# A change to a kernel

A Trainium2 kernel in raw Bass. Each change is traced through the code before it is run; then its result is given, and at the end why.

## The inputs

The reference program's inputs, by name, type and shape:

~~~text
x: float32 [50000, 96]
src: int32 [50000]
dst: int32 [50000]
edge_attr_4: float32 [50000, 4]
L0_gnn_W_node: float32 [96, 96]
L0_gnn_b_node: float32 [96]
L0_gnn_g_node: float32 [96]
L0_gnn_beta_node: float32 [96]
L0_gnn_W_edge: float32 [4, 96]
L0_gnn_b_edge: float32 [96]
L0_gnn_g_edge: float32 [96]
L0_gnn_beta_edge: float32 [96]
L0_gnn_W_msg: float32 [288, 96]
L0_gnn_b_msg: float32 [96]
L0_gnn_g_msg: float32 [96]
L0_gnn_beta_msg: float32 [96]
L1_gnn_W1: float32 [96, 96]
L1_gnn_b1: float32 [96]
L1_gnn_W2: float32 [96, 96]
L1_gnn_b2: float32 [96]
L1_gnn_prelu_a: float32 [96]
~~~

## The kernel

This version passes the check below. Parts that the changes do not touch are left out, as marked.

~~~python
from contextlib import ExitStack
import concourse.bass as bass
from concourse import mybir
P = 128
C = 96
R = C + 2
CNT, DST = C, C + 1
HALF = 4
COLS = HALF * P
WINDOW = 3
WIN = WINDOW * P
EPS = 1e-5
F32 = mybir.dt.float32
BF16 = mybir.dt.bfloat16
I32 = mybir.dt.int32
ALU = mybir.AluOpType
ACT = mybir.ActivationFunctionType
def rounds(eng, n, body, ahead=1):
    for it in range(min(ahead, n)):
        body(it)
    if n > ahead:
        with eng.Fori(ahead, n) as it:
            body(it)
def peeled(it):
    return isinstance(it, int)
def later(it):
    return not (peeled(it) and it == 0)
def wide(ap, n):
    return ap.unsqueeze(2).to_broadcast([ap.shape[0], ap.shape[1], n])
def rowwise(ap, k):
    return ap.unsqueeze(1).to_broadcast([ap.shape[0], k, ap.shape[1]])
def build_program(nc, n, a, out):
# ... lines 33 to 41 left out
    rows = nc.dram_tensor("rows", [area + chunks // 2 * WIN, R], F32, kind="Internal").ap()
    z_tab = [nc.dram_tensor(f"z{i}", [n_pad, C], F32, kind="Internal").ap() for i in (1, 2)]
    x1_tab = nc.dram_tensor("x1", [n_pad, C], F32, kind="Internal").ap()
    lo_tab = nc.dram_tensor("lo", [his * P, 2], I32, kind="Internal").ap()
    with ExitStack() as ctx:
        def maker(c, prefix=""):
            return lambda name, shape, dt=F32: c.enter_context(nc.sbuf_tensor(prefix + name, shape, dt))
        def semaphores(c, prefix=""):
            held = []
            def sem(name):
                held.append(c.enter_context(nc.semaphore(prefix + name)))
                return held[-1]
            c.callback(clear, held)
            return sem, lambda name: [sem(f"{name}_{i}") for i in range(2)]
# ... lines 56 to 58 left out
                def _(pool):
                    for one in held:
                        pool.sem_clear(one)
        gathered_msg = [ctx.enter_context(nc.semaphore(f"gathered_msg{i}")) for i in range(2)]
        pool_sems = {k: [ctx.enter_context(nc.semaphore(f"l{k}_{m}")) for m in ("gathered0", "gathered1", "gathered2", "rows_in")]
                     for k in (1, 2)}
        sb = maker(ctx)
        bank = [ctx.enter_context(nc.psum_tensor(f"bank{i}", [P, 512], F32)) for i in range(8)]
        iota_f = sb("iota_f", [P, P])
        part_f = sb("part_f", [P, 1])
        ident = sb("ident", [P, P])
        base = sb("base", [P, 2 * groups])
        ends_i = sb("ends_i", [P, 2, chunks], I32)
        lo_i = sb("lo_i", [1, his * P * 2], I32)
        flag_i = sb("flag_i", [1, 1], I32)
        w_node = sb("w_node", [C + 1, C])
        w1 = sb("w1", [C, C])
        w2 = sb("w2", [C, C])
        rowp = sb("rowp", [P, 6, C])
        dinv = sb("dinv", [P, chunks])
        w_res = sb("w_res", [C + 1, C])
        with ExitStack() as c1:
            sb1 = maker(c1)
            sem, pair = semaphores(c1, "m_")
            msg = sb1("msg", [P, chunks, R])
            tiles_f = sb1("tiles_f", [P, 2, chunks])
# ... lines 85 to 123 left out
            loaded = sem("loaded"); iotas = sem("iotas"); consts = sem("consts")
# ... lines 125 to 134 left out
            ps_t, ps_f, ps_p, ps_tab, ps_s = bank[0:2], bank[2:4], bank[4:6], bank[6], bank[7]
            loads = [(ends_i[:, 1, :], a["dst"]), (ints[:, 1, 0:chunks], a["dst_next"]), (ends_i[:, 0, :], a["src"]),
                     (w_edge[0:4, :], a["W_edge"]), (w_edge[4:5, :], a["b_edge"]),
                     (w_node[0:C, :], a["W_node"]), (w_node[C:C + 1, :], a["b_node"]),
                     (w_src, a["W_msg"][0:C, :]), (w_dst, a["W_msg"][C:2 * C, :]),
                     (w_ef[0:C, :], a["W_msg"][2 * C:3 * C, :]), (b_msg, a["b_msg"]),
                     (w1, a["W1"]), (w2, a["W2"]), (gb, a["gb"])]
            loads += [(rowp[:, i, :], a[k].to_broadcast([P, C])) for i, k in enumerate(("b1", "b2", "prelu"))]
            all_loaded = 16 * len(loads)
            block = c1.enter_context(nc.Block())
            when = {}
            @block.vector
            def _(dve):
                V = nc.vector
                done = [0]
                def step(ins, name=None):
                    done[0] += 1
                    ins.then_inc(steps, 1)
                    dve.wait_ge(steps, done[0])
                    if name:
                        when[name] = done[0]
# ... lines 156 to 166 left out
                step(V.memset(zeros[:], 0.0))
                step(V.tensor_copy(iota_f[:], iota_i[:]))
                step(V.tensor_scalar(ident[:], iota_f[:], part_f[:, 0:1], None, ALU.is_equal))
                step(V.tensor_copy(w_res[0:C, :], ident[0:C, 0:C]))
                step(V.tensor_scalar(before[:], iota_f[:], part_f[:, 0:1], None, ALU.is_gt))
                step(V.tensor_scalar(pairs_i[:, 0:P], iota_i[:], 1, None, ALU.arith_shift_right))
                step(V.tensor_scalar(pairs_i[:, P:], part_i[:], 1, None, ALU.arith_shift_right))
                step(V.tensor_copy(same_pair[:], pairs_i[:]))
                step(V.tensor_scalar(same_pair[:, 0:P], same_pair[:, 0:P], same_pair[:, P:P + 1], None, ALU.is_equal))
                dve.wait_ge(loaded, all_loaded)
                step(V.tensor_copy(msg[:, :, DST], ends_i[:, 1, :]))
                step(V.tensor_tensor(tiles_f[:, 0, :], ints[:, 1, 0:chunks], msg[:, :, DST], ALU.is_lt))
# ... lines 179 to 183 left out
                def edge_stats(it):
                    for s in range(2):
                        dve.wait_ge(e_relu[s], it + 1)
                        V.bn_stats(st[:, bass.ds(it * 2 + s, 1), :].rearrange("p a k -> p (a k)"),
                                   h[:, s, :]).then_inc(e_stat[s], 1)
# ... lines 189 to 203 left out
                step(V.tensor_tensor(w_ef[C:C + 1, :], ps_s[0:1, 0:C], b_msg[:], ALU.add), "w_ef")
# ... lines 205 to 281 left out
                    step(V.tensor_scalar(diag[:, i, :], ident[0:C, 0:C], sc[:, k, w:w + 1], None, ALU.mult), "diags")
                dve.wait_ge(p_rows, 1)
                step(V.tensor_copy(rowp[:, 3:6, :], ps_s[:, 0:3 * C].rearrange("p (k c) -> p k c", k=3)))
                step(V.tensor_copy(w_res[C:C + 1, :], ps_s[C:C + 1, 3 * C:4 * C]))
            @block.sync
            def _(sp):
                sp.wait_ge(iotas, 4)
                for to, of in loads:
                    sp.dma_start(to[:], of).then_inc(loaded, 16)
                sp.wait_ge(steps, when["zeros"])
                def edge_stats(it):
                    at = [it * (2 * COLS) + s * COLS if peeled(it) else sp.snap(it * (2 * COLS) + s * COLS) for s in range(2)]
                    for s in range(2):
                        if not peeled(it):
                            sp.wait_ge(ea_used[s], it)
                        sp.dma_start(ea[0:5, s, :], a["eaT"][:, bass.ds(at[s], COLS)]).then_inc(ea_in[s], 16)
                rounds(sp, groups, edge_stats)
                def messages(it):
                    at = [it * (2 * COLS) + s * COLS if peeled(it) else sp.snap(it * (2 * COLS) + s * COLS) for s in range(2)]
                    for s in range(2):
                        if peeled(it):
                            sp.wait_ge(ea_used[s], groups)
                        else:
                            sp.wait_ge(e_layer[s], it)
                        sp.dma_start(ea[0:5, s, :], a["eaT"][:, bass.ds(at[s], COLS)]).then_inc(mea_in[s], 16)
                        if not peeled(it):
                            sp.wait_ge(n_layer[s], it)
                        sp.dma_start(xc[:, s, :], a["xT"][:, bass.ds(at[s], COLS)]).then_inc(xc_in[s], 16)
                rounds(sp, groups, messages)
            @block.gpsimd
            def _(pool):
                nc.gpsimd.memset(w_edge[:], 0.0).then_inc(iotas, 1)
                nc.gpsimd.iota(iota_i[:], [[1, P]], base=0, channel_multiplier=0).then_inc(iotas, 1)
                nc.gpsimd.iota(part_i[:], [[0, 1]], base=0, channel_multiplier=1).then_inc(iotas, 1)
                nc.gpsimd.iota(base_i[:], [[COLS, 2 * groups]], base=0, channel_multiplier=0).then_inc(iotas, 1)
                pool.wait_ge(steps, when["consts"])
                def indices(it, s):
                    nc.gpsimd.tensor_copy(idx[:, s], ends_i[:, :, bass.ds(it * (2 * HALF) + s * HALF, HALF)]).then_inc(copied[s], 1)
                def gathers(it, last=False):
                    for s in range(2):
                        if later(it):
                            pool.wait_ge(turned[s], it * 2)
                        pool.wait_ge(copied[s], it + 1)
                        if not peeled(it):
                            pool.sem_inc(passed, 1)
                        for w in range(2):
                            for u in range(HALF):
                                nc.gpsimd.indirect_dma_start(
                                    g_rows[:, s, w, u, :], None, a["x"],
                                    bass.IndirectOffsetOnAxis(idx[:, s, w, u:u + 1], axis=0),
                                ).then_inc(gathered[s], 16)
                            if w == 0 and not (last and s):
                                if s or later(it):
                                    pool.wait_ge(gathered[1 - s], (it + s) * (16 * 2 * HALF))
                                    if not peeled(it):
                                        pool.sem_inc(passed, 1)
                                indices(it + s, 1 - s)
                indices(0, 0)
                rounds(pool, groups - 1, gathers)
                gathers(groups - 1, last=True)
            @block.tensor
            def _(pe):
                T = nc.tensor
                pe.wait_ge(steps, when["consts"])
                def edge_stats(it):
                    for s in range(2):
                        pe.wait_ge(ea_in[s], it * 16 + 16)
                        if not peeled(it):
                            pe.wait_ge(e_relu[s], it)
                        T.matmul(ps_f[s][0:C, :], w_edge[:], ea[:, s, :], start=True, stop=True).then_inc(ea_used[s], 1)
# ... lines 352 to 354 left out
                def messages(it):
                    first = peeled(it)
                    for s in range(2):
# ... lines 358 to 376 left out
                            pe.wait_ge(e_relu[1], groups)
                        else:
                            pe.wait_ge(n_relu[1 - s], it + s)
                        T.matmul(ps_f[1][0:C, :], w_node[:], xc[:, s, :], start=True, stop=True).then_inc(n_layer[s], 1)
                        pe.wait_ge(hot_set[s], it * 2 + 2)
                        for u in range(HALF):
                            last = T.matmul(ps_tab[:, 0:his], hot_a[:, s, u, :], hot_b[:, s, u, :],
                                            start=(first and s == 0 and u == 0), stop=False)
                        last.then_inc(counted[s], 1)
                        pe.wait_ge(src_cols[s], it + 1)
                        pe.wait_ge(dst_cols[s], it + 1)
# ... lines 388 to 464 left out
        for layer in range(3):
            with ExitStack() as c2:
                node_layer(nc, maker(c2, f"l{layer}_"), *semaphores(c2, f"l{layer}_"), c2, layer, groups, chunks,
                           a, out, rows, area, z_tab, x1_tab, bank, iota_f, part_f, ident, base, ends_i, lo_i,
                           pool_sems.get(layer), flag_i, w_node, (w1, w2), rowp, dinv, w_res)
def before(s, it, steps):
    q = s - steps
    return q % 2, it + q // 2
def node_layer(nc, sb, sem, pair, ctx, layer, groups, chunks, a, out, rows, area, z_tab, x1_tab, bank, iota_f,
               part_f, ident, base, ends_i, lo_i, pool_sems, flag_i, w_node, w_conv, rowp, dinv, w_res):
    n_pad = chunks * P
    slope, node_scale, msg_scale, msg_shift = (rowp[:, i, :] for i in range(2, 6))
    width = C if layer else C + 1
    slots = 3
    has_z = layer < 2
    has_ln = layer != 1
    turn_lag = 3 if has_ln else 2
    win = sb("win", [P, 2, 2, WINDOW, R])
    hot = sb("hot", [P, 2, 2 * WINDOW, 2, P])
    numbers = sb("numbers", [P, 2, WINDOW, 2, P])
    acc = sb("acc", [P, 2, 3, HALF, C])
    if layer == 0:
        deg = sb("deg", [P, 2, HALF])
        xc = sb("xc", [C + 1, 2, COLS])
    else:
        zr = sb("zr", [P, 2, HALF, C])
        g_rows = sb("g_rows", [P, slots, 2 * HALF, C])
        idx = sb("idx", [P, slots, 2 * HALF], I32)
    if has_ln:
        xr = sb("xr", [P, 2, HALF, C])
        ln = sb("ln", [P, 2, HALF, 6])
        mv = sb("mv", [P, 2, 6, HALF])
        inv = sb("inv", [P, 2, 3, 2 * HALF])
        lift = sb("lift", [P, 2, HALF])
        o_rows = sb("o_rows", [P, 2, HALF, C])
    if has_z:
# ... lines 501 to 504 left out
    first_node = sb("first_node", [P, 1])
    win_in = pair("win_in")
    z_in, res_in, xc_in = pair("z_in"), pair("res_in"), pair("xc_in")
    hot_set, summed, own, own_x, shifts = (pair(k) for k in ("hot_set", "summed", "own", "own_x", "shifts"))
    own_relu, own_scaled, own_set = pair("own_relu"), pair("own_scaled"), pair("own_set")
    y1, y2, y3, y4, deg_set, deg_used, y_set = (pair(k) for k in ("y1", "y2", "y3", "y4", "deg_set", "deg_used", "y_set"))
    ln_set, mv_set, var_set, inv_set, roots = (pair(k) for k in ("ln_set", "mv_set", "var_set", "inv_set", "roots"))
    lifted, o_set, turned, cols_set, z_ps, z_set = (pair(k) for k in ("lifted", "o_set", "turned", "cols_set", "z_ps", "z_set"))
    o_out, z_st, dinv_set = pair("o_out"), pair("z_st"), pair("dinv_set")
    idx_set = [sem(f"idx_set{i}") for i in range(slots)]
    passed, numbered = sem("passed"), sem("numbered")
    big_in, big_hot, big_sum, big_acc, big_zero, big_key, big_out = (
        sem(k) for k in ("big_in", "big_hot", "big_sum", "big_acc", "big_zero", "big_key", "big_out"))
    if layer:
        gathered, rows_in = pool_sems[0:slots], pool_sems[slots]
    ps_a, ps_h, ps_y, ps_t, ps_z = bank[0:2], bank[2:4], bank[4:6], bank[6], bank[7]
    z_of = z_tab[layer - 1] if layer else None
    z_to = z_tab[layer] if has_z else None
    block = ctx.enter_context(nc.Block())
    def tiles_of(table, at):
        return table[bass.ds(at, COLS), :].rearrange("(j p t) c -> p j (t c)", p=P, t=2)
    def by_pair(rows_of):
        return rows_of.rearrange("p (j t) c -> p j (t c)", t=2)
    def tile(s, k):
        return k * (2 * HALF) + s * HALF
    def exists(half):
        return not peeled(half[1]) or 0 <= half[1] < groups
    def all_steps(eng, step, snapped=False):
        def both(it):
            for s in range(2):
                step(s, it)
        rounds(eng, groups, both, ahead=3)
        for h in range(turn_lag):
            step(h % 2, groups + h // 2)
    if layer:
        @block.gpsimd
        def _(pool):
            def indices(it, s):
                nc.gpsimd.tensor_copy(idx[:, s], ends_i[:, 0, bass.ds(it * (slots * 2 * HALF) + s * 2 * HALF, 2 * HALF)]).then_inc(idx_set[s], 1)
# ... lines 544 to 563 left out
            def three(it):
                for s in range(slots):
                    group(it, s)
# ... lines 567 to 572 left out
    else:
        @block.gpsimd
        def _(pool):
            def own_rows(s, k):
                A = acc[:, s]
                pool.wait_ge(own_relu[s], k + 1)
                if later(k):
                    pool.wait_ge(y_set[s], k)
                nc.gpsimd.tensor_tensor(A[:, 1], A[:, 0], rowwise(node_scale, HALF), ALU.mult).then_inc(own_scaled[s], 1)
                pool.wait_ge(deg_set[s], k + 1)
                nc.gpsimd.tensor_tensor(xr[:, s], wide(deg[:, s], C), rowwise(msg_shift, HALF), ALU.mult).then_inc(shifts[s], 1)
                pool.wait_ge(own_scaled[s], k + 1)
                pool.wait_ge(shifts[s], k + 1)
                nc.gpsimd.tensor_tensor(A[:, 1], A[:, 1], xr[:, s], ALU.add).then_inc(own_set[s], 1)
            def both(it):
                for s in range(2):
                    own_rows(s, it)
            rounds(pool, groups, both)
# ... lines 591 to 635 left out
    def _(dve):
        V = nc.vector
# ... lines 638 to 640 left out
        for w in range(1, WINDOW):
            V.tensor_copy(numbers[:, 0, w], numbers[:, 0, 0]).then_inc(numbered, 1)
        for w in range(WINDOW):
            V.tensor_scalar(numbers[:, 1, w], numbers[:, 0, 0], 2.0 * P, None, ALU.add).then_inc(numbered, 1)
        dve.wait_ge(numbered, 2 * WINDOW + 1)
        flag = dve.value_load(flag_i[0:1, 0:1], min_val=0, max_val=1)
        with dve.If(flag == 1):
            every = hot[:].rearrange("p s w t m -> p (s w t m)")[:, 0:4 * HALF * P].rearrange("p (u t m) -> p u t m", t=2, m=P)
            V.memset(sums[:], 0.0).then_inc(big_zero, 1)
# ... lines 650 to 674 left out
        def one_hots(s, it):
# ... lines 676 to 678 left out
            V.scalar_tensor_tensor(hot[:, s].rearrange("p w t m -> p w (t m)"),
                                   wide(win[:, s, :, :, DST].rearrange("p j w -> p (j w)"), 2 * P),
                                   base[:, bass.ds(it * 2 + s, 1)], numbers[:].rearrange("p j w t m -> p (j w) (t m)"),
                                   ALU.subtract, ALU.is_equal).then_inc(hot_set[s], 1)
        def norm_statistics(s, it, y, width):
            for u in range(HALF):
                V.bn_stats(ln[:, s, u], y[:, u]).then_inc(ln_set[s], 1)
            dve.wait_ge(ln_set[s], it * HALF + HALF)
            V.tensor_tensor(mv[:, s, 0], ln[:, s, :, 1], ln[:, s, :, 4], ALU.add).then_inc(mv_set[s], 1)
            V.tensor_tensor(mv[:, s, 1], ln[:, s, :, 1], ln[:, s, :, 4], ALU.subtract).then_inc(mv_set[s], 1)
            V.tensor_tensor(mv[:, s, 3], ln[:, s, :, 2], ln[:, s, :, 5], ALU.add).then_inc(mv_set[s], 1)
            dve.wait_ge(mv_set[s], it * 5 + 3)
            V.tensor_tensor(mv[:, s, 2], mv[:, s, 1], mv[:, s, 1], ALU.mult).then_inc(mv_set[s], 1)
            V.tensor_scalar(mv[:, s, 5], mv[:, s, 0], 0.5, None, ALU.mult).then_inc(mv_set[s], 1)
            dve.wait_ge(mv_set[s], it * 5 + 5)
            V.scalar_tensor_tensor(mv[:, s, 4], mv[:, s, 2], C / 4, mv[:, s, 3], ALU.mult, ALU.add).then_inc(var_set[s], 1)
            dve.wait_ge(var_set[s], it * 2 + 1)
            V.tensor_scalar(inv[:, s, 0, 0:HALF], mv[:, s, 4], 1.0 / C, EPS, ALU.mult, ALU.add).then_inc(var_set[s], 1)
            dve.wait_ge(var_set[s], it * 2 + 2)
            V.reciprocal(inv[:, s, 1, 0:width], inv[:, s, 0, 0:width]).then_inc(inv_set[s], 1)
        def norm_shift(s, k):
            dve.wait_ge(roots[s], k + 1)
            if layer == 0:
                V.tensor_copy(dinv[:, bass.ds(tile(s, k), HALF)], inv[:, s, 2, HALF:2 * HALF]).then_inc(dinv_set[s], 1)
            V.scalar_tensor_tensor(lift[:, s], mv[:, s, 5], -1.0, inv[:, s, 2, 0:HALF], ALU.mult, ALU.mult).then_inc(lifted[s], 1)
        def nodes_0(s, k):
            A = acc[:, s]
            four = lambda bank, n: bank[s][:, 0:HALF * n].rearrange("p (t c) -> p t c", t=HALF)
            dve.wait_ge(deg_set[s], k + 1)
            V.tensor_scalar(inv[:, s, 0, HALF:2 * HALF], deg[:, s], 1.0, None, ALU.add).then_inc(deg_used[s], 1)
            if later(k):
                dve.wait_ge(o_set[s], k * HALF)
            V.tensor_tensor(A[:, 2], four(ps_a, C + 1)[:, :, 0:C], rowwise(msg_scale, HALF), ALU.mult).then_inc(y1[s], 1)
            dve.wait_ge(own_x[s], k + 1)
            dve.wait_ge(y1[s], k + 1)
            V.tensor_tensor(A[:, 2], four(ps_y, C), A[:, 2], ALU.add).then_inc(y2[s], 1)
            dve.wait_ge(own_set[s], k + 1)
            dve.wait_ge(y2[s], k + 1)
            V.tensor_tensor(A[:, 2], A[:, 2], A[:, 1], ALU.add).then_inc(y_set[s], 1)
            dve.wait_ge(y_set[s], k + 1)
            dve.wait_ge(deg_used[s], k + 1)
            norm_statistics(s, k, A[:, 2], 2 * HALF)
        def nodes_12(s, k):
            A = acc[:, s]
            dve.wait_ge(y1[s], k * HALF + HALF)
            V.tensor_tensor(A[:, 0], A[:, 0], rowwise(rowp[:, layer - 1, :], HALF), ALU.add).then_inc(y2[s], 1)
            if layer == 2 and later(k):
                dve.wait_ge(o_set[s], k * HALF)
            dve.wait_ge(y2[s], k + 1)
            V.scalar_tensor_tensor(A[:, 1], A[:, 0], 0.0, rowwise(slope, HALF), ALU.min, ALU.mult).then_inc(y3[s], 1)
            if layer == 1 and later(k):
                dve.wait_ge(turned[s], k)
            dve.wait_ge(y3[s], k + 1)
            V.scalar_tensor_tensor(A[:, 2], A[:, 0], 0.0, A[:, 1], ALU.max, ALU.add).then_inc(y4[s], 1)
            if layer == 2:
                dve.wait_ge(res_in[s], k * 16 + 16)
                dve.wait_ge(y4[s], k + 1)
                V.tensor_tensor(A[:, 1], A[:, 2], xr[:, s], ALU.add).then_inc(y_set[s], 1)
                dve.wait_ge(y_set[s], k + 1)
                norm_statistics(s, k, A[:, 1], HALF)
        def step(s, it):
            here, one, two = ((s, it) if j == 0 else before(s, it, j) for j in range(3))
            if exists(here):
                one_hots(*here)
            if has_ln and exists(two):
                norm_shift(*two)
            if exists(one):
                (nodes_12 if layer else nodes_0)(*one)
        all_steps(dve, step)
    @block.tensor
    def _(pe):
        T = nc.tensor
# ... lines 751 to 761 left out
        def turn(s, k):
            of = acc[:, s, 2] if layer else o_rows[:, s]
            pe.wait_ge(y4[s] if layer else o_set[s], k + 1 if layer else k * HALF + HALF)
            if s:
                pe.wait_ge(cols_set[0], k + 1)
            elif later(k):
                pe.wait_ge(cols_set[1], k)
            for u in range(HALF):
                last = T.transpose(ps_t[0:C, u * P:(u + 1) * P], of[:, u, :], ident[:])
            last.then_inc(turned[s], 1)
# ... lines 772 to 780 left out
        def sum_edges(s, k):
            pe.wait_ge(hot_set[s], k + 1)
            if later(k):
                pe.wait_ge(y1[s], k * HALF if layer else k)
                if layer == 0:
                    pe.wait_ge(deg_set[s], k)
            if layer:
                pe.wait_ge(z_in[s], k * 16 + 16)
            for u in range(HALF):
                to = ps_a[s][:, u * width:(u + 1) * width]
                for w in range(WINDOW):
                    last = T.matmul(to, hot[:, s, u // 2 * WINDOW + w, u % 2, :], win[:, s, u // 2, w, 0:width],
                                    start=(w == 0), stop=(layer == 0 and w == WINDOW - 1))
                if layer:
                    last = T.matmul(to, ident[:], zr[:, s, u, :], start=False, stop=True)
            last.then_inc(summed[s], 1)
        def own_features(s, k):
            pe.wait_ge(xc_in[s], k * 16 + 16)
            if later(k):
                pe.wait_ge(own_relu[s], k)
            for u in range(HALF):
                T.matmul(ps_h[s][:, u * C:(u + 1) * C], xc[:, s, u // 2 * 2 * P + u % 2:(u // 2 + 1) * 2 * P:2], w_node[:], start=True, stop=True).then_inc(own[s], 1)
            if later(k):
                pe.wait_ge(y2[s], k)
            for u in range(HALF):
                last = T.matmul(ps_y[s][:, u * C:(u + 1) * C], xc[:, s, u // 2 * 2 * P + u % 2:(u // 2 + 1) * 2 * P:2], w_res[:], start=True, stop=True)
            last.then_inc(own_x[s], 1)
        def step(s, it):
            here, old = (s, it), before(s, it, turn_lag)
            if exists(here):
                if layer == 0:
                    own_features(*here)
                sum_edges(*here)
            if has_z and exists(old):
                turn(*old)
            if has_z and exists(old):
                product(*old)
        all_steps(pe, step)
    @block.scalar
    def _(act):
        def own_features(s, k):
            act.wait_ge(own[s], k * HALF + HALF)
            if later(k):
                act.wait_ge(own_scaled[s], k)
            nc.scalar.activation(acc[:, s, 0], ps_h[s][:, 0:HALF * C].rearrange("p (t c) -> p t c", t=HALF), ACT.Relu).then_inc(own_relu[s], 1)
        def sums_out(s, k):
            act.wait_ge(summed[s], k + 1)
            if layer == 0:
                if later(k):
                    act.wait_ge(shifts[s], k)
                    act.wait_ge(deg_used[s], k)
                nc.scalar.copy(deg[:, s], ps_a[s][:, 0:HALF * (C + 1)].rearrange("p (t c) -> p t c", t=HALF)[:, :, C]).then_inc(deg_set[s], 1)
                return
            if later(k):
                act.wait_ge(y4[s], k)
            for u in range(HALF):
                nc.scalar.activation(acc[:, s, 0, u], ps_a[s][:, u * C:(u + 1) * C], ACT.Copy,
                                     scale=dinv[:, bass.ds(tile(s, k) + u, 1)]).then_inc(y1[s], 1)
        def square_roots(s, k):
            act.wait_ge(inv_set[s], k + 1)
            if layer == 0 and later(k):
                act.wait_ge(dinv_set[s], k)
            if later(k):
                act.wait_ge(lifted[s], k)
            width = HALF if layer else 2 * HALF
            nc.scalar.activation(inv[:, s, 2, 0:width], inv[:, s, 1, 0:width], ACT.Sqrt).then_inc(roots[s], 1)
        def norm(s, k):
            act.wait_ge(lifted[s], k + 1)
            if later(k):
                act.wait_ge(o_out[s], k * 16)
                if layer == 0:
                    act.wait_ge(turned[s], k)
            for u in range(HALF):
                nc.scalar.activation(o_rows[:, s, u], acc[:, s, 1 if layer else 2, u], ACT.Identity,
                                     bias=lift[:, s, u:u + 1], scale=inv[:, s, 2, u:u + 1]).then_inc(o_set[s], 1)
            act.wait_ge(o_set[s], k * HALF + HALF)
            act.dma_start(tiles_of(out if layer else x1_tab, k * (2 * COLS) + s * COLS), by_pair(o_rows[:, s])).then_inc(o_out[s], 16)
        def columns(s, k):
            act.wait_ge(turned[s], k + 1)
            if s:
                act.wait_ge(z_ps[0], k + 1)
            elif later(k):
                act.wait_ge(z_ps[1], k)
            nc.scalar.copy(o_cols[:], ps_t[0:C, :]).then_inc(cols_set[s], 1)
        def next_rows(s, k):
# ... lines 866 to 870 left out
            for u in range(HALF):
                nc.scalar.activation(z_out[:, s, u], ps_z[:, u * C:(u + 1) * C], ACT.Copy,
                                     scale=dinv[:, bass.ds(tile(s, k) + u, 1)]).then_inc(z_set[s], 1)
            act.wait_ge(z_set[s], k * HALF + HALF)
            act.dma_start(tiles_of(z_to, k * (2 * COLS) + s * COLS), by_pair(z_out[:, s])).then_inc(z_st[s], 16)
        def step(s, it):
            here, one, two, old = (s, it), before(s, it, 1), before(s, it, 2), before(s, it, turn_lag)
            if exists(here):
                if layer == 0:
                    own_features(*here)
                sums_out(*here)
            if has_z and exists(old):
                columns(*old)
            if has_ln and exists(one):
                square_roots(*one)
            if has_ln and exists(two):
                norm(*two)
            if has_z and exists(old):
                next_rows(*old)
        all_steps(act, step)
        for s in range(2):
            if has_ln:
                act.wait_ge(o_out[s], 16 * groups)
            if has_z:
                act.wait_ge(z_st[s], 16 * groups)
_SHAPE_ROWS = 2 * COLS
# ... lines 897 to 909 left out
    one = np.ones((1, n_pad), np.float32)
# ... lines 911 to 922 left out
def kernel(**inputs):
# ... lines 924 to 927 left out
    args = {k: nc.dram_tensor(f"in_{k}", v.shape, mybir.dt.from_np(v.dtype), kind="ExternalInput").ap()
            for k, v in arrays.items()}
    out = nc.dram_tensor("out_0", (n_pad, C), F32, kind="ExternalOutput").ap()
# ... lines 931 to 934 left out
~~~

## The check

Each version is built for the chip and then run in the instruction-level simulator with its race detector on. The run must end, and the outputs must be finite and agree with the reference within bounds. A version can fail by a data race, a semaphore race, a deadlock, NaN or inf, wrong values, a read of memory that it has not written, or a refusal by the build. The simulator fills memory that was never written with NaN and refuses most reads of bytes that still belong to an earlier tile.

## Change 1, to the kernel above

~~~diff
--- before.py
+++ after.py
@@ -71,12 +71,11 @@
         ends_i = sb("ends_i", [P, 2, chunks], I32)
         lo_i = sb("lo_i", [1, his * P * 2], I32)
         flag_i = sb("flag_i", [1, 1], I32)
-        w_node = sb("w_node", [C + 1, C])
+        w_node = sb("w_node", [C + 1, 2, C])
         w1 = sb("w1", [C, C])
         w2 = sb("w2", [C, C])
         rowp = sb("rowp", [P, 6, C])
         dinv = sb("dinv", [P, chunks])
-        w_res = sb("w_res", [C + 1, C])
         with ExitStack() as c1:
             sb1 = maker(c1)
             sem, pair = semaphores(c1, "m_")
@@ -135,10 +134,10 @@
             ps_t, ps_f, ps_p, ps_tab, ps_s = bank[0:2], bank[2:4], bank[4:6], bank[6], bank[7]
             loads = [(ends_i[:, 1, :], a["dst"]), (ints[:, 1, 0:chunks], a["dst_next"]), (ends_i[:, 0, :], a["src"]),
                      (w_edge[0:4, :], a["W_edge"]), (w_edge[4:5, :], a["b_edge"]),
-                     (w_node[0:C, :], a["W_node"]), (w_node[C:C + 1, :], a["b_node"]),
-                     (w_src, a["W_msg"][0:C, :]), (w_dst, a["W_msg"][C:2 * C, :]),
-                     (w_ef[0:C, :], a["W_msg"][2 * C:3 * C, :]), (b_msg, a["b_msg"]),
-                     (w1, a["W1"]), (w2, a["W2"]), (gb, a["gb"])]
+                     (w_node[0:C, 0, :], a["W_node"]), (w_node[C:C + 1, 0, :], a["b_node"]),
+                     (w_src[:], a["W_msg"][0:C, :]), (w_dst[:], a["W_msg"][C:2 * C, :]),
+                     (w_ef[0:C, :], a["W_msg"][2 * C:3 * C, :]), (b_msg[:], a["b_msg"]),
+                     (w1[:], a["W1"]), (w2[:], a["W2"]), (gb[:], a["gb"])]
             loads += [(rowp[:, i, :], a[k].to_broadcast([P, C])) for i, k in enumerate(("b1", "b2", "prelu"))]
             all_loaded = 16 * len(loads)
             block = c1.enter_context(nc.Block())
@@ -167,7 +166,7 @@
                 step(V.memset(zeros[:], 0.0))
                 step(V.tensor_copy(iota_f[:], iota_i[:]))
                 step(V.tensor_scalar(ident[:], iota_f[:], part_f[:, 0:1], None, ALU.is_equal))
-                step(V.tensor_copy(w_res[0:C, :], ident[0:C, 0:C]))
+                step(V.tensor_copy(w_node[0:C, 1, :], ident[0:C, 0:C]))
                 step(V.tensor_scalar(before[:], iota_f[:], part_f[:, 0:1], None, ALU.is_gt))
                 step(V.tensor_scalar(pairs_i[:, 0:P], iota_i[:], 1, None, ALU.arith_shift_right))
                 step(V.tensor_scalar(pairs_i[:, P:], part_i[:], 1, None, ALU.arith_shift_right))
@@ -282,12 +281,12 @@
                     step(V.tensor_scalar(diag[:, i, :], ident[0:C, 0:C], sc[:, k, w:w + 1], None, ALU.mult), "diags")
                 dve.wait_ge(p_rows, 1)
                 step(V.tensor_copy(rowp[:, 3:6, :], ps_s[:, 0:3 * C].rearrange("p (k c) -> p k c", k=3)))
-                step(V.tensor_copy(w_res[C:C + 1, :], ps_s[C:C + 1, 3 * C:4 * C]))
+                step(V.tensor_copy(w_node[C:C + 1, 1, :], ps_s[C:C + 1, 3 * C:4 * C]))
             @block.sync
             def _(sp):
                 sp.wait_ge(iotas, 4)
                 for to, of in loads:
-                    sp.dma_start(to[:], of).then_inc(loaded, 16)
+                    sp.dma_start(to, of).then_inc(loaded, 16)
                 sp.wait_ge(steps, when["zeros"])
                 def edge_stats(it):
                     at = [it * (2 * COLS) + s * COLS if peeled(it) else sp.snap(it * (2 * COLS) + s * COLS) for s in range(2)]
@@ -377,7 +376,7 @@
                             pe.wait_ge(e_relu[1], groups)
                         else:
                             pe.wait_ge(n_relu[1 - s], it + s)
-                        T.matmul(ps_f[1][0:C, :], w_node[:], xc[:, s, :], start=True, stop=True).then_inc(n_layer[s], 1)
+                        T.matmul(ps_f[1][0:C, :], w_node[:, 0, :], xc[:, s, :], start=True, stop=True).then_inc(n_layer[s], 1)
                         pe.wait_ge(hot_set[s], it * 2 + 2)
                         for u in range(HALF):
                             last = T.matmul(ps_tab[:, 0:his], hot_a[:, s, u, :], hot_b[:, s, u, :],
@@ -466,19 +465,20 @@
             with ExitStack() as c2:
                 node_layer(nc, maker(c2, f"l{layer}_"), *semaphores(c2, f"l{layer}_"), c2, layer, groups, chunks,
                            a, out, rows, area, z_tab, x1_tab, bank, iota_f, part_f, ident, base, ends_i, lo_i,
-                           pool_sems.get(layer), flag_i, w_node, (w1, w2), rowp, dinv, w_res)
+                           pool_sems.get(layer), flag_i, w_node, (w1, w2), rowp, dinv)
 def before(s, it, steps):
     q = s - steps
     return q % 2, it + q // 2
 def node_layer(nc, sb, sem, pair, ctx, layer, groups, chunks, a, out, rows, area, z_tab, x1_tab, bank, iota_f,
-               part_f, ident, base, ends_i, lo_i, pool_sems, flag_i, w_node, w_conv, rowp, dinv, w_res):
+               part_f, ident, base, ends_i, lo_i, pool_sems, flag_i, w_node, w_conv, rowp, dinv):
     n_pad = chunks * P
     slope, node_scale, msg_scale, msg_shift = (rowp[:, i, :] for i in range(2, 6))
     width = C if layer else C + 1
     slots = 3
     has_z = layer < 2
     has_ln = layer != 1
-    turn_lag = 3 if has_ln else 2
+    turn_lag = 4 if has_ln else 2
+    last_lag = 4 if layer == 0 else 3 if has_ln else 2
     win = sb("win", [P, 2, 2, WINDOW, R])
     hot = sb("hot", [P, 2, 2 * WINDOW, 2, P])
     numbers = sb("numbers", [P, 2, WINDOW, 2, P])
@@ -493,8 +493,10 @@
     if has_ln:
         xr = sb("xr", [P, 2, HALF, C])
         ln = sb("ln", [P, 2, HALF, 6])
-        mv = sb("mv", [P, 2, 6, HALF])
-        inv = sb("inv", [P, 2, 3, 2 * HALF])
+        mv = sb("mv", [P, 2, 5, HALF])
+        dev = sb("dev", [P, 2, 2, HALF])
+        inv = sb("inv", [P, 2, HALF])
+        offsets = sb("offsets", [P, 2])
         lift = sb("lift", [P, 2, HALF])
         o_rows = sb("o_rows", [P, 2, HALF, C])
     if has_z:
@@ -505,10 +507,11 @@
     first_node = sb("first_node", [P, 1])
     win_in = pair("win_in")
     z_in, res_in, xc_in = pair("z_in"), pair("res_in"), pair("xc_in")
-    hot_set, summed, own, own_x, shifts = (pair(k) for k in ("hot_set", "summed", "own", "own_x", "shifts"))
+    hot_set, summed, own_x, shifts = (pair(k) for k in ("hot_set", "summed", "own_x", "shifts"))
     own_relu, own_scaled, own_set = pair("own_relu"), pair("own_scaled"), pair("own_set")
-    y1, y2, y3, y4, deg_set, deg_used, y_set = (pair(k) for k in ("y1", "y2", "y3", "y4", "deg_set", "deg_used", "y_set"))
-    ln_set, mv_set, var_set, inv_set, roots = (pair(k) for k in ("ln_set", "mv_set", "var_set", "inv_set", "roots"))
+    y1, y2, y3, y4, deg_set, y_set = (pair(k) for k in ("y1", "y2", "y3", "y4", "deg_set", "y_set"))
+    ln_set, mv_set, var_set, roots = (pair(k) for k in ("ln_set", "mv_set", "var_set", "roots"))
+    deg_root, rstd_set = pair("deg_root"), pair("rstd_set")
     lifted, o_set, turned, cols_set, z_ps, z_set = (pair(k) for k in ("lifted", "o_set", "turned", "cols_set", "z_ps", "z_set"))
     o_out, z_st, dinv_set = pair("o_out"), pair("z_st"), pair("dinv_set")
     idx_set = [sem(f"idx_set{i}") for i in range(slots)]
@@ -517,7 +520,7 @@
         sem(k) for k in ("big_in", "big_hot", "big_sum", "big_acc", "big_zero", "big_key", "big_out"))
     if layer:
         gathered, rows_in = pool_sems[0:slots], pool_sems[slots]
-    ps_a, ps_h, ps_y, ps_t, ps_z = bank[0:2], bank[2:4], bank[4:6], bank[6], bank[7]
+    ps_a, ps_own, ps_t, ps_z = bank[0:2], (bank[2:4], bank[4:6]), bank[6], bank[7]
     z_of = z_tab[layer - 1] if layer else None
     z_to = z_tab[layer] if has_z else None
     block = ctx.enter_context(nc.Block())
@@ -525,6 +528,8 @@
         return table[bass.ds(at, COLS), :].rearrange("(j p t) c -> p j (t c)", p=P, t=2)
     def by_pair(rows_of):
         return rows_of.rearrange("p (j t) c -> p j (t c)", t=2)
+    def own_part(s, j, part):
+        return ps_own[j][s][:, 0:4 * C].rearrange("p (t k c) -> p t k c", t=2, k=2)[:, :, part, :]
     def tile(s, k):
         return k * (2 * HALF) + s * HALF
     def exists(half):
@@ -534,7 +539,7 @@
             for s in range(2):
                 step(s, it)
         rounds(eng, groups, both, ahead=3)
-        for h in range(turn_lag):
+        for h in range(last_lag):
             step(h % 2, groups + h // 2)
     if layer:
         @block.gpsimd
@@ -575,7 +580,7 @@
         def _(pool):
             def own_rows(s, k):
                 A = acc[:, s]
-                pool.wait_ge(own_relu[s], k + 1)
+                pool.wait_ge(own_relu[s], k * 2 + 2)
                 if later(k):
                     pool.wait_ge(y_set[s], k)
                 nc.gpsimd.tensor_tensor(A[:, 1], A[:, 0], rowwise(node_scale, HALF), ALU.mult).then_inc(own_scaled[s], 1)
@@ -643,6 +648,9 @@
         for w in range(WINDOW):
             V.tensor_scalar(numbers[:, 1, w], numbers[:, 0, 0], 2.0 * P, None, ALU.add).then_inc(numbered, 1)
         dve.wait_ge(numbered, 2 * WINDOW + 1)
+        if has_ln:
+            V.memset(offsets[:, 0:1], EPS).then_inc(numbered, 1)
+            V.memset(offsets[:, 1:2], 1.0).then_inc(numbered, 1)
         flag = dve.value_load(flag_i[0:1, 0:1], min_val=0, max_val=1)
         with dve.If(flag == 1):
             every = hot[:].rearrange("p s w t m -> p (s w t m)")[:, 0:4 * HALF * P].rearrange("p (u t m) -> p u t m", t=2, m=P)
@@ -680,70 +688,85 @@
                                    wide(win[:, s, :, :, DST].rearrange("p j w -> p (j w)"), 2 * P),
                                    base[:, bass.ds(it * 2 + s, 1)], numbers[:].rearrange("p j w t m -> p (j w) (t m)"),
                                    ALU.subtract, ALU.is_equal).then_inc(hot_set[s], 1)
-        def norm_statistics(s, it, y, width):
+        def norm_1(s, k):
+            dve.wait_ge(ln_set[s], k * HALF + HALF)
+            V.tensor_tensor(mv[:, s, 0], ln[:, s, :, 1], ln[:, s, :, 4], ALU.add).then_inc(mv_set[s], 1)
+            V.tensor_tensor(mv[:, s, 1], ln[:, s, :, 1], ln[:, s, :, 4], ALU.subtract).then_inc(mv_set[s], 1)
+            V.tensor_tensor(mv[:, s, 2], ln[:, s, :, 2], ln[:, s, :, 5], ALU.add).then_inc(mv_set[s], 1)
+        def norm_2(s, k):
+            dve.wait_ge(mv_set[s], k * 4 + 3)
+            V.scalar_tensor_tensor(mv[:, s, 3], mv[:, s, 1], 0.25, mv[:, s, 1], ALU.mult, ALU.mult).then_inc(mv_set[s], 1)
+        def norm_3(s, k):
+            if later(k):
+                dve.wait_ge(roots[s], k)
+            dve.wait_ge(mv_set[s], k * 4 + 4)
+            V.scalar_tensor_tensor(mv[:, s, 4], mv[:, s, 2], 1.0 / C, mv[:, s, 3], ALU.mult, ALU.add).then_inc(var_set[s], 1)
+        def norm_4(s, k):
+            if later(k):
+                dve.wait_ge(o_set[s], k * HALF)
+            dve.wait_ge(roots[s], k + 1)
+            V.reciprocal(inv[:, s], dev[:, s, 0]).then_inc(rstd_set[s], 1)
+            if layer == 0:
+                dve.wait_ge(deg_root[s], k + 1)
+                V.reciprocal(dinv[:, bass.ds(tile(s, k), HALF)], dev[:, s, 1]).then_inc(dinv_set[s], 1)
+        def norm_5(s, k):
+            dve.wait_ge(rstd_set[s], k + 1)
+            V.scalar_tensor_tensor(lift[:, s], mv[:, s, 0], -0.5, inv[:, s], ALU.mult, ALU.mult).then_inc(lifted[s], 1)
+        def statistics(s, k, y):
+            dve.wait_ge(y_set[s], k + 1)
             for u in range(HALF):
                 V.bn_stats(ln[:, s, u], y[:, u]).then_inc(ln_set[s], 1)
-            dve.wait_ge(ln_set[s], it * HALF + HALF)
-            V.tensor_tensor(mv[:, s, 0], ln[:, s, :, 1], ln[:, s, :, 4], ALU.add).then_inc(mv_set[s], 1)
-            V.tensor_tensor(mv[:, s, 1], ln[:, s, :, 1], ln[:, s, :, 4], ALU.subtract).then_inc(mv_set[s], 1)
-            V.tensor_tensor(mv[:, s, 3], ln[:, s, :, 2], ln[:, s, :, 5], ALU.add).then_inc(mv_set[s], 1)
-            dve.wait_ge(mv_set[s], it * 5 + 3)
-            V.tensor_tensor(mv[:, s, 2], mv[:, s, 1], mv[:, s, 1], ALU.mult).then_inc(mv_set[s], 1)
-            V.tensor_scalar(mv[:, s, 5], mv[:, s, 0], 0.5, None, ALU.mult).then_inc(mv_set[s], 1)
-            dve.wait_ge(mv_set[s], it * 5 + 5)
-            V.scalar_tensor_tensor(mv[:, s, 4], mv[:, s, 2], C / 4, mv[:, s, 3], ALU.mult, ALU.add).then_inc(var_set[s], 1)
-            dve.wait_ge(var_set[s], it * 2 + 1)
-            V.tensor_scalar(inv[:, s, 0, 0:HALF], mv[:, s, 4], 1.0 / C, EPS, ALU.mult, ALU.add).then_inc(var_set[s], 1)
-            dve.wait_ge(var_set[s], it * 2 + 2)
-            V.reciprocal(inv[:, s, 1, 0:width], inv[:, s, 0, 0:width]).then_inc(inv_set[s], 1)
-        def norm_shift(s, k):
-            dve.wait_ge(roots[s], k + 1)
-            if layer == 0:
-                V.tensor_copy(dinv[:, bass.ds(tile(s, k), HALF)], inv[:, s, 2, HALF:2 * HALF]).then_inc(dinv_set[s], 1)
-            V.scalar_tensor_tensor(lift[:, s], mv[:, s, 5], -1.0, inv[:, s, 2, 0:HALF], ALU.mult, ALU.mult).then_inc(lifted[s], 1)
         def nodes_0(s, k):
             A = acc[:, s]
-            four = lambda bank, n: bank[s][:, 0:HALF * n].rearrange("p (t c) -> p t c", t=HALF)
-            dve.wait_ge(deg_set[s], k + 1)
-            V.tensor_scalar(inv[:, s, 0, HALF:2 * HALF], deg[:, s], 1.0, None, ALU.add).then_inc(deg_used[s], 1)
-            if later(k):
-                dve.wait_ge(o_set[s], k * HALF)
-            V.tensor_tensor(A[:, 2], four(ps_a, C + 1)[:, :, 0:C], rowwise(msg_scale, HALF), ALU.mult).then_inc(y1[s], 1)
-            dve.wait_ge(own_x[s], k + 1)
-            dve.wait_ge(y1[s], k + 1)
-            V.tensor_tensor(A[:, 2], four(ps_y, C), A[:, 2], ALU.add).then_inc(y2[s], 1)
-            dve.wait_ge(own_set[s], k + 1)
-            dve.wait_ge(y2[s], k + 1)
-            V.tensor_tensor(A[:, 2], A[:, 2], A[:, 1], ALU.add).then_inc(y_set[s], 1)
-            dve.wait_ge(y_set[s], k + 1)
-            dve.wait_ge(deg_used[s], k + 1)
-            norm_statistics(s, k, A[:, 2], 2 * HALF)
+            def one():
+                if later(k):
+                    dve.wait_ge(o_set[s], k * HALF)
+                dve.wait_ge(summed[s], k + 1)
+                V.tensor_tensor(A[:, 2], ps_a[s][:, 0:HALF * (C + 1)].rearrange("p (t c) -> p t c", t=HALF)[:, :, 0:C],
+                                rowwise(msg_scale, HALF), ALU.mult).then_inc(y1[s], 1)
+            def two():
+                dve.wait_ge(own_x[s], k + 1)
+                dve.wait_ge(y1[s], k + 1)
+                for j in range(2):
+                    V.tensor_tensor(A[:, 2, 2 * j:2 * j + 2], own_part(s, j, 1), A[:, 2, 2 * j:2 * j + 2], ALU.add).then_inc(y2[s], 1)
+            def three():
+                dve.wait_ge(own_set[s], k + 1)
+                dve.wait_ge(y2[s], k * 2 + 2)
+                V.tensor_tensor(A[:, 2], A[:, 2], A[:, 1], ALU.add).then_inc(y_set[s], 1)
+            return one, two, three, lambda: statistics(s, k, A[:, 2])
         def nodes_12(s, k):
             A = acc[:, s]
-            dve.wait_ge(y1[s], k * HALF + HALF)
-            V.tensor_tensor(A[:, 0], A[:, 0], rowwise(rowp[:, layer - 1, :], HALF), ALU.add).then_inc(y2[s], 1)
-            if layer == 2 and later(k):
-                dve.wait_ge(o_set[s], k * HALF)
-            dve.wait_ge(y2[s], k + 1)
-            V.scalar_tensor_tensor(A[:, 1], A[:, 0], 0.0, rowwise(slope, HALF), ALU.min, ALU.mult).then_inc(y3[s], 1)
-            if layer == 1 and later(k):
-                dve.wait_ge(turned[s], k)
-            dve.wait_ge(y3[s], k + 1)
-            V.scalar_tensor_tensor(A[:, 2], A[:, 0], 0.0, A[:, 1], ALU.max, ALU.add).then_inc(y4[s], 1)
-            if layer == 2:
-                dve.wait_ge(res_in[s], k * 16 + 16)
-                dve.wait_ge(y4[s], k + 1)
-                V.tensor_tensor(A[:, 1], A[:, 2], xr[:, s], ALU.add).then_inc(y_set[s], 1)
-                dve.wait_ge(y_set[s], k + 1)
-                norm_statistics(s, k, A[:, 1], HALF)
+            def one():
+                dve.wait_ge(y1[s], k * HALF + HALF)
+                V.tensor_tensor(A[:, 0], A[:, 0], rowwise(rowp[:, layer - 1, :], HALF), ALU.add).then_inc(y2[s], 1)
+            def two():
+                if layer == 2 and later(k):
+                    dve.wait_ge(o_set[s], k * HALF)
+                dve.wait_ge(y2[s], k + 1)
+                V.scalar_tensor_tensor(A[:, 1], A[:, 0], 0.0, rowwise(slope, HALF), ALU.min, ALU.mult).then_inc(y3[s], 1)
+            def three():
+                if layer == 1 and later(k):
+                    dve.wait_ge(turned[s], k)
+                dve.wait_ge(y3[s], k + 1)
+                V.scalar_tensor_tensor(A[:, 2], A[:, 0], 0.0, A[:, 1], ALU.max, ALU.add).then_inc(y4[s], 1)
+            def four():
+                if layer == 2:
+                    dve.wait_ge(res_in[s], k * 16 + 16)
+                    dve.wait_ge(y4[s], k + 1)
+                    V.tensor_tensor(A[:, 1], A[:, 2], xr[:, s], ALU.add).then_inc(y_set[s], 1)
+                    statistics(s, k, A[:, 1])
+            return one, two, three, four
         def step(s, it):
             here, one, two = ((s, it) if j == 0 else before(s, it, j) for j in range(3))
             if exists(here):
                 one_hots(*here)
-            if has_ln and exists(two):
-                norm_shift(*two)
-            if exists(one):
-                (nodes_12 if layer else nodes_0)(*one)
+            values = (nodes_12 if layer else nodes_0)(*one) if exists(one) else ()
+            norms = (norm_1, norm_2, norm_3, norm_4, norm_5) if has_ln and exists(two) else ()
+            for j in range(5):
+                if j < len(norms):
+                    norms[j](*two)
+                if j < len(values):
+                    values[j]()
         all_steps(dve, step)
     @block.tensor
     def _(pe):
@@ -786,49 +809,46 @@
                     pe.wait_ge(deg_set[s], k)
             if layer:
                 pe.wait_ge(z_in[s], k * 16 + 16)
+                T.matmul(ps_a[s][:, 0:HALF * C], ident[:], zr[:, s].rearrange("p t c -> p (t c)"), start=True, stop=False)
             for u in range(HALF):
-                to = ps_a[s][:, u * width:(u + 1) * width]
                 for w in range(WINDOW):
-                    last = T.matmul(to, hot[:, s, u // 2 * WINDOW + w, u % 2, :], win[:, s, u // 2, w, 0:width],
-                                    start=(w == 0), stop=(layer == 0 and w == WINDOW - 1))
-                if layer:
-                    last = T.matmul(to, ident[:], zr[:, s, u, :], start=False, stop=True)
+                    last = T.matmul(ps_a[s][:, u * width:(u + 1) * width], hot[:, s, u // 2 * WINDOW + w, u % 2, :],
+                                    win[:, s, u // 2, w, 0:width], start=(layer == 0 and w == 0), stop=(w == WINDOW - 1))
             last.then_inc(summed[s], 1)
         def own_features(s, k):
             pe.wait_ge(xc_in[s], k * 16 + 16)
             if later(k):
-                pe.wait_ge(own_relu[s], k)
+                pe.wait_ge(own_relu[s], k * 2)
+                pe.wait_ge(y2[s], k * 2)
             for u in range(HALF):
-                T.matmul(ps_h[s][:, u * C:(u + 1) * C], xc[:, s, u // 2 * 2 * P + u % 2:(u // 2 + 1) * 2 * P:2], w_node[:], start=True, stop=True).then_inc(own[s], 1)
-            if later(k):
-                pe.wait_ge(y2[s], k)
-            for u in range(HALF):
-                last = T.matmul(ps_y[s][:, u * C:(u + 1) * C], xc[:, s, u // 2 * 2 * P + u % 2:(u // 2 + 1) * 2 * P:2], w_res[:], start=True, stop=True)
+                to = ps_own[u // 2][s][:, (u % 2) * 2 * C:(u % 2 + 1) * 2 * C]
+                last = T.matmul(to, xc[:, s, u // 2 * 2 * P + u % 2:(u // 2 + 1) * 2 * P:2],
+                                w_node[:].rearrange("p k c -> p (k c)"), start=True, stop=True)
             last.then_inc(own_x[s], 1)
         def step(s, it):
             here, old = (s, it), before(s, it, turn_lag)
+            if has_z and exists(old):
+                turn(*old)
             if exists(here):
                 if layer == 0:
                     own_features(*here)
                 sum_edges(*here)
-            if has_z and exists(old):
-                turn(*old)
             if has_z and exists(old):
                 product(*old)
         all_steps(pe, step)
     @block.scalar
     def _(act):
         def own_features(s, k):
-            act.wait_ge(own[s], k * HALF + HALF)
+            act.wait_ge(own_x[s], k + 1)
             if later(k):
                 act.wait_ge(own_scaled[s], k)
-            nc.scalar.activation(acc[:, s, 0], ps_h[s][:, 0:HALF * C].rearrange("p (t c) -> p t c", t=HALF), ACT.Relu).then_inc(own_relu[s], 1)
+            for j in range(2):
+                nc.scalar.activation(acc[:, s, 0, 2 * j:2 * j + 2], own_part(s, j, 0), ACT.Relu).then_inc(own_relu[s], 1)
         def sums_out(s, k):
             act.wait_ge(summed[s], k + 1)
             if layer == 0:
                 if later(k):
                     act.wait_ge(shifts[s], k)
-                    act.wait_ge(deg_used[s], k)
                 nc.scalar.copy(deg[:, s], ps_a[s][:, 0:HALF * (C + 1)].rearrange("p (t c) -> p t c", t=HALF)[:, :, C]).then_inc(deg_set[s], 1)
                 return
             if later(k):
@@ -837,13 +857,15 @@
                 nc.scalar.activation(acc[:, s, 0, u], ps_a[s][:, u * C:(u + 1) * C], ACT.Copy,
                                      scale=dinv[:, bass.ds(tile(s, k) + u, 1)]).then_inc(y1[s], 1)
         def square_roots(s, k):
-            act.wait_ge(inv_set[s], k + 1)
-            if layer == 0 and later(k):
+            act.wait_ge(var_set[s], k + 1)
+            if later(k):
+                act.wait_ge(rstd_set[s], k)
+            nc.scalar.activation(dev[:, s, 0], mv[:, s, 4], ACT.Sqrt, bias=offsets[:, 0:1]).then_inc(roots[s], 1)
+        def degree_roots(s, k):
+            act.wait_ge(deg_set[s], k + 1)
+            if later(k):
                 act.wait_ge(dinv_set[s], k)
-            if later(k):
-                act.wait_ge(lifted[s], k)
-            width = HALF if layer else 2 * HALF
-            nc.scalar.activation(inv[:, s, 2, 0:width], inv[:, s, 1, 0:width], ACT.Sqrt).then_inc(roots[s], 1)
+            nc.scalar.activation(dev[:, s, 1], deg[:, s], ACT.Sqrt, bias=offsets[:, 1:2]).then_inc(deg_root[s], 1)
         def norm(s, k):
             act.wait_ge(lifted[s], k + 1)
             if later(k):
@@ -852,7 +874,7 @@
                     act.wait_ge(turned[s], k)
             for u in range(HALF):
                 nc.scalar.activation(o_rows[:, s, u], acc[:, s, 1 if layer else 2, u], ACT.Identity,
-                                     bias=lift[:, s, u:u + 1], scale=inv[:, s, 2, u:u + 1]).then_inc(o_set[s], 1)
+                                     bias=lift[:, s, u:u + 1], scale=inv[:, s, u:u + 1]).then_inc(o_set[s], 1)
             act.wait_ge(o_set[s], k * HALF + HALF)
             act.dma_start(tiles_of(out if layer else x1_tab, k * (2 * COLS) + s * COLS), by_pair(o_rows[:, s])).then_inc(o_out[s], 16)
         def columns(s, k):
@@ -874,19 +896,23 @@
             act.wait_ge(z_set[s], k * HALF + HALF)
             act.dma_start(tiles_of(z_to, k * (2 * COLS) + s * COLS), by_pair(z_out[:, s])).then_inc(z_st[s], 16)
         def step(s, it):
-            here, one, two, old = (s, it), before(s, it, 1), before(s, it, 2), before(s, it, turn_lag)
+            here, one, two, three, old = (s, it), *(before(s, it, j) for j in (1, 2, 3, turn_lag))
+            if has_z and exists(old):
+                columns(*old)
+            if has_ln and exists(three):
+                norm(*three)
             if exists(here):
                 if layer == 0:
                     own_features(*here)
                 sums_out(*here)
-            if has_z and exists(old):
-                columns(*old)
-            if has_ln and exists(one):
-                square_roots(*one)
+            if layer == 0 and exists(one):
+                degree_roots(*one)
             if has_ln and exists(two):
-                norm(*two)
+                square_roots(*two)
             if has_z and exists(old):
                 next_rows(*old)
+        if has_ln:
+            act.wait_ge(numbered, 2 * WINDOW + 3)
         all_steps(act, step)
         for s in range(2):
             if has_ln:
~~~

### Trace

1. Hunks in diff order.
- `w_node` becomes `[C + 1, 2, C]` and absorbs `w_res`. `loads` name sub-slices, `sp.dma_start(to, of)` drops `[:]`, and the messages matmul uses `w_node[:, 0, :]`.
- `turn_lag` is 4 (layers 0, 2) or 2 (layer 1). `last_lag` is 4, 2, 3 for layers 0, 1, 2.
- `mv` has 5 rows; `dev`, `inv [P,2,HALF]` and `offsets` are new. `own`, `deg_used` and `inv_set` go; `deg_root` and `rstd_set` come.
- `ps_own` is banks 2,3 and 4,5, with `own_part` splitting each bank's columns. `own_relu` and layer 0's `y2` now count two per half.
- DVE: `offsets` memsets, `norm_1`..`norm_5` interleaved with value stages.
- PE: `zr` added by one 384-column matmul, merged own matmul, `turn` first. ACT: `degree_roots`, lag-2 `square_roots`, lag-3 `norm`, new order.

2. Who writes `w_node` under its new name? Part 0 rows 0..95 and row 96 come by DMA. Part 1 rows 0..95 come from `ident`, and row 96 from `ps_s[C:C + 1, 3 * C:4 * C]`, start partition 96 on both sides. The flattened moving operand is 97 x 192, contiguous, into 192 PSUM columns. The stationary slice `w_node[:, 0, :]` is 97 x 96. Every printed entry of `loads` is now a slice, so dropping `[:]` is harmless.

3. Does the drain run far enough? Let half h = 2*it + s. In layer 0 the last half is 2g-1 and its turn is at step 2g+3, which is tail h=3; `range(4)` reaches it. In layer 2 `norm` at lag 3 ends at tail h=2, and `range(3)` reaches it. Layer 1 needs lag 2 and has it. In the peeled part, `before(0, 2, 4)` gives (0, 0), while it=1 gives -1 and `exists` rejects it. The loop starts at it=3, so its symbolic halves are at least it-2 = 1.

4. Are the counts right? `own_relu`: half (s,0) gives 2, and Pool waits `k * 2 + 2` = 2; PE before k=1 waits 2. Layer 0 `y2`: `three` waits 2 at k=0, and PE waits `k * 2` = 2 at k=1. `mv_set`: three from `norm_1`, one from `norm_2`; waits 3, 4, then 7, 8. `numbered`: 2*3+1 = 7, two memsets make 9, and ACT waits `2 * WINDOW + 3` = 9. That ACT wait covers the writes of `offsets` before either Sqrt bias reads it.

5. Could the new order deadlock in layer 0? Take step i.
- PE `turn(i-4)` waits `o_set` from ACT `norm(i-4)`, at ACT step i-1. That waits `lifted(i-4)` from DVE step i-2.
- In DVE step i-2, `norm_4(i-4)` waits `roots(i-4)`, from ACT step i-2, which waits `var_set(i-4)` set by `norm_3` one stage earlier on DVE.
- DVE `one(i-3)` there waits `o_set` of half i-5, which ACT step i-2 issues before its `own_features`.
- `three(i-3)` waits `own_set(i-3)`; Pool needs `own_relu` and `deg_set` from ACT step i-3.
- ACT `columns(i-4)` waits for `turn`, now first in PE step i. `next_rows(i-4)` is last in ACT step i and waits for `product`, behind `sum_edges(i)`, which needs `hot_set(i)` from the head of DVE step i.
Each edge points to an earlier step or earlier stage, so no cycle appears on the printed lines. Part of `product` and `next_rows` is left out.

6. Layers 1 and 2. Layer 1 `turn(h)` at PE step h+2 waits `y4(h)` from DVE step h+1, and `three(h+2)` at DVE step h+3 waits `turned(h)`. Layer 2 `two(h+2)` at DVE step h+3 waits `o_set(h)`; ACT issues that norm ahead of `sums_out` in step h+3. No cycle.

7. Are the small buffers protected? `mv[:, s, 4]` is rewritten after `roots >= k`; `dev[:, s, 0]` after `rstd_set >= k`; `dev[:, s, 1]` after `dinv_set >= k`. `inv` and `lift` are rewritten after `o_set >= k*HALF`. `mv[:, s, 0]`, read by `norm_5(h)`, is rewritten by `norm_1(h+2)`, after a value stage has waited `o_set(h)`, itself after `lifted(h)`. `ln` is rewritten after `mv_set` was seen.

8. What went with `deg_used`? ACT `sums_out(h+2)` overwrites `deg[s]` with only the `shifts` wait, while ACT `degree_roots(h)` reads it one step earlier. At h = 0 no semaphore covers that read. Both are ScalarE instructions, read first and write second, and the Trainium skill's PSUM page calls the ScalarE queue strict FIFO. The later write therefore sits behind the read; a detector demanding a semaphore for this order would object.

9. PSUM sharing. Formerly DVE waited `deg_set` before reading `ps_a`; now `one` waits `summed[s] >= k + 1`, as does ACT's `nc.scalar.copy(deg...)`. Are the two reads of bank s ordered? For k >= 1, `one(h)` also waits `o_set` of h-2, from ACT step h+1, behind `sums_out(h)` of step h on a FIFO engine. For k = 0 that wait is skipped: halves 0 and 1 let both engines read bank 0 or 1 on one increment. The same holds for `own_part(s, j, 1)` on DVE against `own_part(s, j, 0)` on ACT in banks 2..5, since `two` waits `own_x` and `y1`, neither ordered after `own_relu`.

10. Weight of step 9. The PSUM page states that ScalarE read with VectorE read of one bank and quadrant collides on silicon. The bytes are only read, so memory contents do not depend on the order. Whether the simulator's detector counts a read against a read is not settled by the printed code. PE's later writes do wait: `y1` and `deg_set` for `ps_a`, `own_relu` and `y2` for `ps_own`.

11. Arithmetic. Old variance: (C/4*d² + M)/C + EPS. New: M/C + 0.25*d², with EPS as the Sqrt bias; equal. `lift` is -0.5*sum*inv, as before. `dinv` is 1/sqrt(deg + 1), as before.
In `sum_edges` the 384-column matmul has `start=True`, clears the bank once and sets its columns; the windows then add with start=False. Layer 0 keeps start on w==0, each column group finishing before the next clears bits. The two own matmuls in one bank do not accumulate across the second clear.

12. Does `dinv` reach `next_rows` in time? `degree_roots(i-2)` at ACT step i-1 waits `dinv_set` of half i-4, before `next_rows(i-4)`. In the tail, `norm` waits `lifted`, issued on DVE behind the `dinv` reciprocal; part of `next_rows` is left out.

13. Weighing. Counts, lags, writers and values close. The open points are the k=0 shared-bank reads of step 9, and less so the `deg` reuse of step 8. The riskiest access is DVE's read of `ps_a` on `summed`; PE's overwrite of it is closed by `pe.wait_ge(y1[s], k * HALF if layer else k)` and the `deg_set` wait. A pass is forecast, with a bank conflict as the main alternative.

Verdict before the run: it passes the check (chance of passing: 60 in 100).

### Result

The version failed with a data race.

~~~text
PsumBankConflict: PSUM bank conflict (core 0): Activation READ(bank0) and the earlier DVE READ(bank0) both use PSUM bank 0, partitions 0-31, and nothing orders them: the earlier instruction is DVE instruction #689 and engine Activation is only synchronized with DVE instructions through #687.
Prior Instruction I-1438 : DVE TensorTensor wait:S[l0_summed_0]>=1 out=[dt.float32@l0_acc_set+768:[[2304, 128], [1, 384]]] in=[dt.float32@bank0_set:[[512, 128], [97, 4], [1, 96]], dt.float32@rowp_set+384:[[576, 128], [0, 4], [1, 96]]] op=AluOpType.mult  update:S[l0_y1_0]++1
Current Instruction I-2094 : ACT TensorCopy wait:S[l0_summed_0]>=1 out=[dt.float32@l0_deg_set:[[8, 128], [1, 4]]] in=[dt.float32@bank0_set+96:[[512, 128], [97, 4]]]  update:S[l0_deg_set_0]++1
Prior Instruction Traceback:
  File 
~~~

## Trying a fix

Step 9 found it: `l0_summed_0` released DVE #689 (I-1438) and ACT I-2094 onto bank0. DVE must wait `deg_set` there, and `own_relu` before banks 2 to 5. Step 8's `deg` reader also lost its release with `deg_used`; `deg_root` supplies it. The traceback is cut.

~~~diff
--- before.py
+++ after.py
@@ -722,9 +722,10 @@
                 if later(k):
                     dve.wait_ge(o_set[s], k * HALF)
-                dve.wait_ge(summed[s], k + 1)
+                dve.wait_ge(deg_set[s], k + 1)
                 V.tensor_tensor(A[:, 2], ps_a[s][:, 0:HALF * (C + 1)].rearrange("p (t c) -> p t c", t=HALF)[:, :, 0:C],
                                 rowwise(msg_scale, HALF), ALU.mult).then_inc(y1[s], 1)
             def two():
                 dve.wait_ge(own_x[s], k + 1)
+                dve.wait_ge(own_relu[s], k * 2 + 2)
                 dve.wait_ge(y1[s], k + 1)
                 for j in range(2):
@@ -850,4 +851,5 @@
                 if later(k):
                     act.wait_ge(shifts[s], k)
+                    act.wait_ge(deg_root[s], k)
                 nc.scalar.copy(deg[:, s], ps_a[s][:, 0:HALF * (C + 1)].rearrange("p (t c) -> p t c", t=HALF)[:, :, C]).then_inc(deg_set[s], 1)
                 return
~~~

The DVE reads of banks 0 to 5 now follow the ACT reads of the same half, and PE already waits for both readers before it rewrites. `own_relu` rises by two per half, hence `k * 2 + 2`. All new waits look at ACT instructions at least one step older, so no cycle arises. The remaining risk is a second fault hidden behind the first, possibly in left-out lines such as those of `next_rows`. Chance of passing: 80 in 100.

The patched version stopped with an error in the simulator.

~~~text
RuntimeError: I-3376: start=False matmul into bank0 outside an open accumulation group in that PSUM bank (none started, already stopped, or the data belongs to another group): missing start=True?
~~~

### A second try, on top of the first

The bank conflict no longer shows; another fault that it hid does. The message names I-3376, a `start=False` matmul into bank0, but no layer; layers 1 and 2 of `sum_edges` fit it. There the change opens one group with the 384-column `ident` matmul, `start=True, stop=False`. For u = 0 the windows add with `start=False`, and w = 2 carries `stop=True` from `stop=(w == WINDOW - 1)`, which closes the bank's only group. For u = 1, w = 0 adds with `start=False` to a closed group. Earlier each u opened and closed its own group. The repair must stop once, at u = 3, w = 2, in these layers; layer 0 opens a group per u and keeps its four stops. A new start per u would overwrite the `zr` rows.

~~~diff
--- before.py
+++ after.py
@@ -815,5 +815,6 @@
                 for w in range(WINDOW):
                     last = T.matmul(ps_a[s][:, u * width:(u + 1) * width], hot[:, s, u // 2 * WINDOW + w, u % 2, :],
-                                    win[:, s, u // 2, w, 0:width], start=(layer == 0 and w == 0), stop=(w == WINDOW - 1))
+                                    win[:, s, u // 2, w, 0:width], start=(layer == 0 and w == 0),
+                                    stop=(w == WINDOW - 1 and (layer == 0 or u == HALF - 1)))
             last.then_inc(summed[s], 1)
         def own_features(s, k):
~~~

One start and one stop now enclose the thirteen matmuls of a half in layers 1 and 2, and the reader waits for `summed`, raised by the last of them. Values do not change, since the stop flag moves no data. The risk is that the simulator ties a group to the columns of one matmul: then the 96-column adds inside the 384-column group, or its single 96-column stop, would be refused. The message speaks of the bank, so a pass is likelier. Chance of passing: 80 in 100.

The patched version passed the check.

The run confirms both mends together, though not on a chip: the `deg_set` wait cures the read conflict, and the single stop satisfies the simulator's group check. DVE's multiply of a half can no longer overlap ACT's degree copy. "DVE must wait `deg_set` there, and `own_relu`" says too much: `deg_set` already sits behind `own_features` in ACT's FIFO. Nor did "Step 8's `deg` reader" lose a release: `deg_used` guarded DVE's read of `deg`, which the change removed, while `degree_roots` is a new reader on ACT itself. The `own_relu` and `deg_root` waits were not tested alone.

## Why change 1 failed

The Trainium skill's PSUM page decides the first fault: two engines may not use one bank and quadrant at once, reads against reads included. Before the change, `dve.wait_ge(deg_set[s], k + 1)` at the head of `nodes_0` held the DVE read back, and `ps_h` and `ps_y` lay in separate banks.

A chip would be harmed when the reads overlap: the page gives `PSUM_COLLISION`, status 1004, and wrong data for colliding readers.

The second fault rests on a check of the simulator, as the message puts it: here these `start=False` matmuls need a group still open in their bank, and the first stop closes it. By the same page `last_mm` has no observable effect on trn2, where the `has_written` bits decide whether a matmul adds, so the early stops alone would not change the sums there.

The trace in hindsight. Step 9 found the pair in banks 0 and 1 and the like pair in banks 2 to 5. Step 10 then went wrong. It said "The bytes are only read, so memory contents do not depend on the order" and left open whether a read against a read counts. The page whose collision it cited also says that colliding readers mostly get wrong data, so the step should have closed as a certain lack of order.

Step 11 checked only the start flags of `sum_edges`. It said "the windows then add with start=False" and did not follow `stop=(w == WINDOW - 1)`, which fires four times inside a group opened once. The patched version stops that group once.

Step 13 named DVE's read of `ps_a` on `summed` as the riskiest access, but closed it only against PE's later overwrite and forecast a pass. The printed diff settles it: for half 0 the removed `deg_set` wait was the only order, since `o_set` is waited only under `if later(k):`.

To carry over. When a change moves a ScalarE or VectorE read of PSUM to wait directly on the matmul's semaphore, or puts two engines' data into one bank, check that the two reads are ordered against each other on the first trip too. On trn2 two reads of one bank and quadrant by different engines collide when they overlap in time. When one matmul opens a group for several later ones, follow the stop flags as well as the start flags: the simulator wants the stop on the last of them.
